# A change to a kernel

A Trainium2 kernel in raw Bass. Each change is traced through the code before it is run; then its result is given, and at the end why.

## The inputs

From the reference program:

~~~python
kernel_name = 'mk_recurrent_d1_jaxref_r8_c84225'
_drawn_inputs = setup_inputs
def setup_inputs(seed: int=0):
    np.random.seed(seed)
    _w = jnp.asarray
    def _L0_attn_setup():
        import jax, jax.numpy as jnp
        import numpy as np
        H = 16
        EPS = 1e-12
        def _l2norm(t):
            n = jnp.sqrt(jnp.sum(t * t, axis=-1, keepdims=True))
            return t / jnp.maximum(n, EPS)
        key = jax.random.key(seed)
        ks = jax.random.split(key, 7)
        B, L, D = (2, 256, 128)
        s = 0.02
        return {'x': jax.random.normal(ks[0], (B, L, D), dtype=jnp.float32), 'Wq': jax.random.normal(ks[1], (D, D), dtype=jnp.float32) * s, 'Wk': jax.random.normal(ks[2], (D, D), dtype=jnp.float32) * s, 'Wv': jax.random.normal(ks[3], (D, D), dtype=jnp.float32) * s, 'Wo': jax.random.normal(ks[4], (D, D), dtype=jnp.float32) * s, 'Wb': jax.random.normal(ks[5], (D, H), dtype=jnp.float32) * s, 'bb': jnp.zeros((H,), dtype=jnp.float32)}
    _L0_attn_in = _L0_attn_setup()
    def _L0_ffn_setup():
        import jax, jax.numpy as jnp
        import numpy as np
        B, S, D, F, E = (8, 128, 128, 512, 8)
        EPS = 1e-05
        key = jax.random.key(seed)
        ks = jax.random.split(key, 4)
        s = 0.02
        return {'input_features': jax.random.normal(ks[0], (B, S, D), jnp.float32), 'centroids': jax.random.normal(ks[1], (E, D), jnp.float32) * 0.1, 'ln_g': jnp.ones((E, D), jnp.float32), 'ln_b': jnp.zeros((E, D), jnp.float32), 'w1': jax.random.normal(ks[2], (E, D, F), jnp.float32) * s, 'b1': jnp.zeros((E, F), jnp.float32), 'w2': jax.random.normal(ks[3], (E, F, D), jnp.float32) * s, 'b2': jnp.zeros((E, D), jnp.float32)}
    _L0_ffn_in = _L0_ffn_setup()
    _d = {'L0_attn_x': _L0_attn_in['x'], 'L0_attn_Wq': _L0_attn_in['Wq'], 'L0_attn_Wk': _L0_attn_in['Wk'], 'L0_attn_Wv': _L0_attn_in['Wv'], 'L0_attn_Wo': _L0_attn_in['Wo'], 'L0_attn_Wb': _L0_attn_in['Wb'], 'L0_attn_bb': _L0_attn_in['bb'], 'L0_ffn_centroids': _L0_ffn_in['centroids'], 'L0_ffn_ln_g': _L0_ffn_in['ln_g'], 'L0_ffn_ln_b': _L0_ffn_in['ln_b'], 'L0_ffn_w1': _L0_ffn_in['w1'], 'L0_ffn_b1': _L0_ffn_in['b1'], 'L0_ffn_w2': _L0_ffn_in['w2'], 'L0_ffn_b2': _L0_ffn_in['b2']}
    _x0 = _d['L0_attn_x']
    _d['L0_attn_x'] = jax.random.normal(jax.random.fold_in(jax.random.key(seed), 1), (8, 512, 128), dtype=_x0.dtype)
    del _x0
    return _d
def setup_inputs(seed=0):
    import zlib
    import numpy as np
    out = dict(_drawn_inputs(seed))
    spreads = {'L0_attn_bb': (0.0, 0.746),
     'L0_ffn_ln_g': (1.0, 0.6),
     'L0_ffn_ln_b': (0.0, 0.8),
     'L0_ffn_b1': (0.0, 0.8),
     'L0_ffn_b2': (0.0, 0.586)}
    factors = {'L0_attn_Wb': 5.661, 'L0_ffn_centroids': 3.4, 'L0_ffn_w1': 6.354, 'L0_ffn_w2': 4.988}
    for name, (base, spread) in spreads.items():
        noise = np.random.default_rng([zlib.crc32(name.encode()), seed]).standard_normal(out[name].shape)
        drawn = base * np.exp(spread * noise) if base else spread * noise
        out[name] = jnp.asarray(drawn.astype(out[name].dtype))
    for name, factor in factors.items():
        out[name] = (out[name] * factor).astype(out[name].dtype)
    return out
~~~

## The kernel

This version passes the check below. Parts that the changes do not touch are left out, as marked.

~~~python
from contextlib import ExitStack
import concourse.bass as bass
from concourse import mybir
F32 = mybir.dt.float32
BF16 = mybir.dt.bfloat16
I32 = mybir.dt.int32
ALU = mybir.AluOpType
ACT = mybir.ActivationFunctionType
AX = mybir.AxisListType
P = 128
D = 128
H, DH = 16, 8
SEQS, SEQ = 8, 512
NT = SEQS * SEQ // P
TPS = SEQ // P
E, F = 8, 512
FC = F // P
TOKENS = NT * P
SLOTS = NT + E - 1
LEAD = 3
ALL = SLOTS + LEAD
KVW = DH * H * DH
BANK = 512
CQ, CK, CV, CB, CA = 0, D, 2 * D, 3 * D, 3 * D + H
PW = CA + E
RX, RALPHA, RSC1, RSH1, RSC2, RSH2, RS = 0, D, D + 1, D + 2, D + 3, D + 4, D + 5
HALF_ROW = RS
RW = 2 * HALF_ROW
LN_EPS = 1e-5
NORM_EPS2 = 1e-24
NOWHERE = 8192.0
RB = 3
RG = 12
EARLY = 6
FIRST = 3
def build(nc, x, wq, wk, wv, wo, wb, bb, cent, ln_g, ln_b, w1, b1, w2, b2, out):
    rows_dram = nc.dram_tensor("token_rows", (TOKENS, RW), F32).ap()
    first_dram = nc.dram_tensor("token_rows_first_units", (TOKENS, HALF_ROW), F32).ap()
    xt = x.rearrange("s (j p) d -> p (s j) d", p=P)
    out_rows = out.rearrange("s l d -> (s l) d")
    ctx = ExitStack()
    with ctx:
        def sb(name, shape, dt=F32):
            return ctx.enter_context(nc.sbuf_tensor(name, shape, dt))
        def sem(name):
            return ctx.enter_context(nc.semaphore(name))
        row = sb("row", [P, NT, RW])
        proj = sb("proj", [P, NT, PW])
        wcat = sb("wcat", [D, PW])
        wo_sb = sb("wo_sb", [D, D])
        small = sb("small", [(3 + FC) * E, D])
        gb = sb("gb", [D, 2 * E])
        bb_bc = sb("bb_bc", [P, H])
        w1_sb = sb("w1_sb", [D, E, F])
        w2_sb = sb("w2_sb", [P, E, FC, D])
        b1_sb = sb("b1_sb", [P, E, FC])
        b2_sb = sb("b2_sb", [1, E, D])
        w1s = [sb(f"w1s{i}", [D, F]) for i in range(2)]
        ones_row = sb("ones_row", [1, P])
        col = sb("col", [P, D])
        colhead = sb("colhead", [P, H, DH])
        pidx = sb("pidx", [P, 1])
        pidx_i = sb("pidx_i", [P, 1], I32)
        phead_i = sb("phead_i", [P, 1], I32)
        phead = sb("phead", [P, 1])
        pplus = sb("pplus", [P, 1])
        rev = sb("rev", [P, E])
        steps = sb("steps", [P, NT])
        tileno = sb("tileno", [P, NT])
        slotno = sb("slotno", [P, ALL])
        ident = sb("ident", [P, P])
        tri = sb("tri", [P, P])
        before = sb("before", [P, P], BF16)
        ones = sb("ones", [P, P], BF16)
        same_head = sb("same_head", [P, P])
        st1 = sb("st1", [P, NT, 6])
        st2 = sb("st2", [P, NT, 6])
        mean1 = sb("mean1", [P, NT])
        var1 = sb("var1", [P, NT])
        mean2 = sb("mean2", [P, NT])
        var2 = sb("var2", [P, NT])
        tmp = sb("tmp", [P, NT])
        kv = sb("kv", [P, 2, KVW])
        xs = [sb("xs", [P, TPS, D]), kv[:, 0, 0:TPS * D].rearrange("p (j c) -> p j c", j=TPS)]
        qk = xs[0][:, :, :].rearrange("p (i a) c -> p i (a c)", i=2)
        xT = sb("xT", [D, 2, P])
        m = sb("m", [P, KVW])
        sq = [z.rearrange("p (j c) -> p j c", j=TPS) for z in (m[:, :], kv[:, 1, :])]
        ss = sb("ss", [P, NT, 2, H])
        rnorm = sb("rnorm", [P, NT, 2, H])
        mx = sb("mx", [P, NT])
        mw = sb("mw", [P, NT])
        oh_all = sb("oh", [P, NT + 1, E], BF16)
        oh = oh_all[:, 0:NT, :]
        pe8 = [sb(f"pe8{i}", [P, 4 + E]) for i in range(2)]
        pos = sb("pos", [P, NT])
        pos_i = sb("pos_i", [P, NT], I32)
        pa_i = sb("pa_i", [P, NT], I32)
        pb_i = sb("pb_i", [P, NT], I32)
        pa = sb("pa", [P, NT])
        pb = sb("pb", [P, NT])
        inv = sb("inv", [P, 2, ALL])
        nothing = sb("nothing", [P, ALL])
        tok = sb("tok", [P, ALL])
        past = sb("past", [P, ALL])
        gidx = sb("gidx", [P, ALL], I32)
        uidx = sb("uidx", [P, EARLY], I32)
        sidx = sb("sidx", [P, ALL], I32)
        scmp = sb("scmp", [1, ALL, E - 1])
        sexp = sb("sexp", [1, ALL])
        sexp_i = sb("sexp_i", [1, ALL], I32)
        WORK = max(RB * (F + 5 * D), NT * (3 * H + 2 * E + P // 2 + 3 * ALL // 2))
        work = sb("work", [P, WORK])
        used = [0]
        def part(words):
            used[0] += words
            assert used[0] <= WORK
            return work[:, used[0] - words:used[0]]
        logit = part(NT * H).rearrange("p (n h) -> p n h", n=NT)
        tmp_n = part(NT * 2 * H).rearrange("p (n a h) -> p n a h", n=NT, a=2)
        eq = part(NT * E).rearrange("p (n e) -> p n e", n=NT)
        cmp = part(NT * E).rearrange("p (e n) -> p e n", e=E)
        ohb = part(NT * P // 2).bitcast(BF16).rearrange("p (n c) -> p n c", n=NT)
        oha = part(NT * 3 * ALL // 2).bitcast(BF16).rearrange("p (a n s) -> p a n s", n=NT, a=3)
        apart = tmp_n[:, 0:P // (2 * H), :, :].rearrange("p n a h -> p (n a h)")
        attn = sb("attn", [P, 2, D])
        state = sb("state", [P, TPS - 1, D])
        qT = sb("qT", [P, 2, P])
        aT = xT
        rg = proj
        used[0] = 0
        xl, xlT, y, sg, o = (part(RB * D).rearrange("p (r c) -> p r c", r=RB) for _ in range(5))
        hT = part(RB * F).rearrange("p (r c t) -> p r c t", r=RB, c=FC)
        xn = proj[:, RG:2 * RG, 0:D]
        u = kv[:, 0, 0:RB * D].rearrange("p (r c) -> p r c", r=RB)
        bank = ctx.enter_context(nc.psum_tensor("bank", [P, 8, BANK], F32))
        prefix = bank[:, 0:4, :].rearrange("p (i a) c -> p i (a c)", i=2)
        small_ps = bank[:, 6, 0:(3 + FC) * E]
        ranks_ps = bank[:, 6, 0:(NT + 1) * E]
        rank_ps, total_ps = ranks_ps[:, 0:NT * E], ranks_ps[:, NT * E:]
        inv_ps = bank[:, 7, 0:2 * ALL]
        st_ps = bank[:, 4, 0:D]
        qT_ps = bank[:, 5, 0:P]
        aT_ps = bank[:, 6, 0:P]
        s_ps = bank[:, 7, 0:D]
        hT_ps = [bank[:, i, :] for i in (0, 1)]
        xlT_ps = bank[:, 5, 0:P]
        y_ps = [bank[:, i, 0:D] for i in (6, 7)]
        names = """w_in small_in bb_in wo_in ffn_in iota_ok const_ok small_T small_ok dv
            st1_ok var1_ok sqrt1_ok scale1_ok xs_ok xs_act_ok st2_ok xT_ps_ok xT_ok pj_ps_ok pj_ok sq_ok
            sum_ok ss_ok ln2_ok logit_ok lnk_ok lnq_ok r2_ok sig_ok mx_ok alpha_ok pl bvs_ok q_scale_ok scalars_ok
            oh_ok rank_ok digits_ok valid_ok oneh_ok apart_ok ohb_ok inv_ok inv_read idx_ok
            bv_ok qn_ok kv_ok pre_ok m_ok red_ok qk_ok qT_ps_ok qT_ok st_ps_ok st_ok aT_ps_ok aT_ok s_ps_ok s_ok rows_x_out rows_out
            xn_ok xl_ok xlT_ps_ok xlT_ok w1_ok hT_ps_ok b1_ok hT_ok y_ps_ok z_ok u_ok sg_ok y2_ok o_ok o_free"""
        S = {n: sem(n) for n in names.split()}
        (w_in, small_in, bb_in, wo_in, ffn_in, iota_ok, const_ok, small_T, small_ok, dv,
         st1_ok, var1_ok, sqrt1_ok, scale1_ok, xs_ok, xs_act_ok, st2_ok, xT_ps_ok, xT_ok, pj_ps_ok, pj_ok, sq_ok,
         sum_ok, ss_ok, ln2_ok, logit_ok, lnk_ok, lnq_ok, r2_ok, sig_ok, mx_ok, alpha_ok, pl, bvs_ok, q_scale_ok, scalars_ok,
         oh_ok, rank_ok, digits_ok, valid_ok, oneh_ok, apart_ok, ohb_ok, inv_ok, inv_read, idx_ok,
         bv_ok, qn_ok, kv_ok, pre_ok, m_ok, red_ok, qk_ok, qT_ps_ok, qT_ok, st_ps_ok, st_ok, aT_ps_ok, aT_ok, s_ps_ok,
         s_ok, rows_x_out, rows_out,
         xn_ok, xl_ok, xlT_ps_ok, xlT_ok, w1_ok, hT_ps_ok, b1_ok, hT_ok, y_ps_ok, z_ok, u_ok, sg_ok, y2_ok,
         o_ok, o_free) = S.values()
        x_in = [sem(f"x_in{i}") for i in range(SEQS // 2)]
        gath = [sem(f"gath{i}") for i in range(RG)]
        scat = [sem(f"scat{i}") for i in range(RB)]
        def real(s):
            return not isinstance(s, int) or 0 <= s < SLOTS
        def ahead(eng, *values):
            return [v if isinstance(v, int) else eng.snap(v) for v in values]
        def slot_steps(eng, step, keep, ahead_by):
            known = {}
            def expert_of(s, k):
                if k not in known:
                    at = sexp_i[0:1, s:s + 1] if isinstance(s, int) else sexp_i[0:1, bass.ds(s, 1)]
                    known[k] = eng.value_load(at, min_val=0, max_val=E - 1)
                return known[k]
            for s in range(FIRST):
                step(s, s, 0, expert_of)
            carried = {k: eng.alloc_register(f"expert_{k}") for k in range(FIRST - keep, FIRST + ahead_by)}
            for k, reg in carried.items():
                eng.reg_mov(reg, expert_of(k, k))
            with eng.Fori(0, (SLOTS - FIRST) // RG) as it:
                known.clear()
                for k, reg in carried.items():
                    known[k] = eng.snap(reg, min_val=0, max_val=E - 1)
                for k in range(FIRST, FIRST + RG):
                    step(it * RG + k, k, it, expert_of)
                for k, reg in carried.items():
                    eng.reg_mov(reg, expert_of(it * RG + k + RG, k + RG))
            known.clear()
            for k, reg in carried.items():
                known[SLOTS - FIRST + k] = eng.snap(reg, min_val=0, max_val=E - 1)
            for s in range(SLOTS, SLOTS + FIRST):
                step(s, s, 0, expert_of)
        halves = slice(0, NT // 2), slice(NT // 2, NT)
        block = ctx.enter_context(nc.Block())
        @block.sync
        def _(sp):
            for i in range(SEQS // 2):
                two = slice(i * 2 * TPS, (i + 1) * 2 * TPS)
                sp.dma_start(row[:, two, RX:RX + D], xt[:, two, :]).then_inc(x_in[i], 16)
            sp.dma_start(bb_bc[:, :], bb.partition_broadcast(P)).then_inc(bb_in, 16)
            sp.wait_ge(w_in, 64)
            sp.dma_start(wo_sb[:, :], wo).then_inc(wo_in, 16)
            sp.dma_start(w1_sb[:, :, :], w1.rearrange("e d f -> d e f")).then_inc(ffn_in, 16)
            sp.dma_start(w2_sb[:, :, :, :], w2.rearrange("e (c p) d -> p e c d", p=P)).then_inc(ffn_in, 16)
            sp.dma_start(b2_sb[:, :, :], b2.unsqueeze(0)).then_inc(ffn_in, 16)
            sp.wait_ge(alpha_ok, 1)
            sp.wait_ge(scalars_ok, 1)
            sp.dma_start(first_dram.rearrange("(n p) c -> p n c", p=P), row[:, :, 0:RS]).then_inc(rows_x_out, 16)
            with sp.Fori(0, SEQS) as b:
                sp.wait_ge(s_ok, b * TPS + TPS)
                sp.dma_start(rows_dram[bass.ds(b * SEQ, SEQ), :].rearrange("(j p) c -> p j c", p=P),
                             row[:, bass.ds(b * TPS, TPS), :]).then_inc(rows_out, 16)
        @block.gpsimd
        def _(pool):
            g = nc.gpsimd
            def iota(ap, pattern, base=0, per_partition=0):
                return g.iota(ap, pattern, base=base, channel_multiplier=per_partition, allow_small_or_imprecise_dtypes=True)
            iota(pidx_i[:, :], [[0, 1]], per_partition=1)
            iota(col[:, :], [[1, D]])
            iota(pidx[:, :], [[0, 1]], per_partition=1)
            iota(pplus[:, :], [[0, 1]], base=1, per_partition=1)
            iota(colhead[:, :, :], [[1, H], [0, DH]])
            iota(rev[:, :], [[-1, E]], base=E)
            iota(steps[:, :], [[P, NT]])
            iota(tileno[:, :], [[1, NT]])
            iota(slotno[:, :], [[1, ALL]]).then_inc(iota_ok, 1)
            def squares(b, i, width):
                pool.wait_ge(pj_ok, b * TPS + TPS + TPS)
                pool.wait_ge(sum_ok, b + 1)
                p4 = proj[:, bass.ds(b * TPS, TPS), CQ:CQ + width]
                g.tensor_tensor(sq[i][:, :, 0:width], p4, p4, ALU.mult).then_inc(sq_ok, 1)
            with pool.Fori(0, SEQS // 2 - 1) as pair:
                for i in range(2):
                    squares(pair * 2 + i, i, 2 * D)
            squares(SEQS - 2, 0, 2 * D)
            squares(SEQS - 1, 1, D)
            pool.wait_ge(lnq_ok, 2)
            a_q, r_q, t_q = ss[:, :, 0, :], rnorm[:, :, 0, :], tmp_n[:, :, 0, :]
            g.tensor_tensor(t_q, r_q, r_q, ALU.mult).then_inc(pl, 1)
            pool.wait_ge(pl, 1)
            g.tensor_tensor(t_q, t_q, a_q, ALU.mult).then_inc(pl, 1)
            pool.wait_ge(pl, 2)
            g.tensor_scalar(t_q, t_q, -0.5, 1.5, ALU.mult, ALU.add).then_inc(pl, 1)
            pool.wait_ge(pl, 3)
            g.tensor_tensor(r_q, r_q, t_q, ALU.mult).then_inc(q_scale_ok, 1)
            pool.wait_ge(q_scale_ok, 1)
            def scale_values(b):
                v4 = proj[:, bass.ds(b * TPS, TPS), CV:CV + D].rearrange("p j (h e) -> p j h e", e=DH)
                g.tensor_tensor(v4, v4, rnorm[:, bass.ds(b * TPS, TPS), 1, :].unsqueeze(3).to_broadcast([P, TPS, H, DH]),
                                ALU.mult).then_inc(bv_ok, 1)
            def norm_queries(b):
                q4 = proj[:, bass.ds(b * TPS, TPS), CQ:CQ + D].rearrange("p j (h d) -> p j h d", d=DH)
                g.tensor_tensor(q4, q4, rnorm[:, bass.ds(b * TPS, TPS), 0, :].unsqueeze(3).to_broadcast([P, TPS, H, DH]),
                                ALU.mult).then_inc(qn_ok, 1)
# ... lines 258 to 276 left out
            scale_values(0)
            outer_products(0, True)
            with pool.Fori(1, SEQS - 1) as b:
                outer_products(b, True)
            outer_products(SEQS - 1, False)
            pool.wait_ge(rows_x_out, 16)
# ... lines 283 to 285 left out
            def gather(s, to, source, index):
                g.indirect_dma_start(rg[:, s % RG, to], None, source[:, :],
                                     bass.IndirectOffsetOnAxis(ap=index[:, s:s + 1], axis=0)).then_inc(gath[s % RG], 16)
            def write(s):
                if s >= 2:
                    pool.wait_ge(scat[(s - 2) % RB], 16 * ((s - 2) // RB) + 16)
                    pool.sem_inc(o_free, 1)
                pool.wait_ge(o_ok, s + 1)
                g.indirect_dma_start(out_rows[:, :], bass.IndirectOffsetOnAxis(ap=sidx[:, s:s + 1], axis=0),
                                     o[:, s % RB, :], None, bounds_check=TOKENS - 1,
                                     oob_is_err=False).then_inc(scat[s % RB], 16)
# ... lines 297 to 315 left out
        def _(act):
# ... lines 317 to 330 left out
            def rough_scale_1(i):
                n = halves[i]
                act.wait_ge(var1_ok, i + 1)
                a.activation(tmp[:, n], var1[:, n], ACT.Ln).then_inc(sqrt1_ok, 1)
                act.wait_ge(sqrt1_ok, 2 * i + 1)
                a.activation(row[:, n, RSC1], tmp[:, n], ACT.Exp, scale=-0.5).then_inc(sqrt1_ok, 1)
# ... lines 337 to 339 left out
            def xn_of(b, i, j):
                r = row[:, bass.ds(b * TPS + j, 1), :].rearrange("p o c -> p (o c)")
                a.activation(xs[i][:, j, :], r[:, RX:RX + D], ACT.Identity, bias=r[:, RSH1:RSH1 + 1],
                             scale=r[:, RSC1:RSC1 + 1]).then_inc(xs_act_ok, 1)
            def out_xT(c, j):
                act.wait_ge(xT_ps_ok, c)
                a.copy(xT[:, j % 2, :], bank[:, 4 + j % 2, 0:P]).then_inc(xT_ok, 1)
            def sequence(b, i, more_xn, more_xT):
                n = b * TPS
                c = ahead(act, *(n + j + 1 for j in range(TPS + 1)))
                if more_xn:
                    before_b = ahead(act, b)[0]
                for j in range(TPS):
                    if j < TPS - 1 or more_xT:
                        out_xT(c[j + 1], j + 1)
                    if j in (0, 1) and more_xn:
                        if j == 0:
                            act.wait_ge(st2_ok, before_b)
                        xn_of(b + 1, 1 - i, 2 + j)
                    act.wait_ge(pj_ps_ok, c[j])
                    a.copy(proj[:, bass.ds(n + j, 1), :], bank[:, j:j + 1, 0:PW]).then_inc(pj_ok, 1)
                    if j == 1 and isinstance(b, int) and b == 0:
                        rough_scale_1(1)
# ... lines 363 to 365 left out
            out_xT(1, 0)
            sequence(0, 0, False, True)
            act.wait_ge(scale1_ok, 2)
            with act.Fori(0, (SEQS - 2) // 2) as pair:
                for i in (1, 0):
                    sequence(pair * 2 + 2 - i, i, True, True)
            sequence(SEQS - 1, 1, False, False)
            act.wait_ge(ln2_ok, 1)
            a.activation(tmp[:, :], var2[:, :], ACT.Ln).then_inc(r2_ok, 1)
            act.wait_ge(r2_ok, 1)
            a.activation(row[:, :, RSC2], tmp[:, :], ACT.Exp, scale=-0.5).then_inc(r2_ok, 1)
            for i, done in ((1, lnk_ok), (0, lnq_ok)):
                act.wait_ge(ss_ok, 2 - i)
                a.activation(tmp_n[:, :, i, :], ss[:, :, i, :], ACT.Ln).then_inc(done, 1)
                act.wait_ge(done, 1)
                a.activation(rnorm[:, :, i, :], tmp_n[:, :, i, :], ACT.Exp, scale=-0.5).then_inc(done, 1)
            act.wait_ge(logit_ok, 1)
            a.activation(logit, logit, ACT.Sigmoid).then_inc(sig_ok, 1)
            act.wait_ge(mx_ok, 1)
            a.activation(row[:, :, RALPHA], mx[:, :], ACT.Sigmoid).then_inc(alpha_ok, 1)
            act.wait_ge(xT_ps_ok, NT)
            def out_s(n, c, r):
                act.wait_ge(s_ps_ok, c)
                a.copy(row[:, bass.ds(n, 1), RS:RS + D], s_ps.unsqueeze(1)).then_inc(s_ok, 1)
            def out_aT(c, r):
                act.wait_ge(aT_ps_ok, c)
                a.copy(aT[:, r, :], aT_ps).then_inc(aT_ok, 1)
            def stage(n, j):
                a.copy(qk[:, j % 2:j % 2 + 1, :], proj[:, bass.ds(n, 1), CQ:CQ + 2 * D]).then_inc(qk_ok, 1)
            def partition_one_hot(n):
                if not isinstance(n, int) or n:
                    act.wait_ge(ohb_ok, n)
                a.activation(apart, col[:, :], ACT.Square, bias=pb[:, bass.ds(n, 1)], scale=-1.0).then_inc(apart_ok, 1)
                act.wait_ge(apart_ok, n + 1)
                a.activation(ohb[:, bass.ds(n, 1), :].rearrange("p o c -> p (o c)"), apart, ACT.Relu, bias=1.0,
                             scale=-1.0).then_inc(ohb_ok, 1)
            def tiles(b, first, last):
                at = range(0 if first else -1, TPS)
                c = dict(zip(at, ahead(act, *(b * TPS + j for j in at))))
                g = ahead(act, *(b * (TPS - 1) + j for j in range(TPS)))
                for j in range(TPS):
                    n = b * TPS + j
                    if j:
                        act.wait_ge(qT_ps_ok, g[j])
                        a.copy(qT[:, j % 2, :], qT_ps).then_inc(qT_ok, 1)
                    if j >= 2 or not first:
                        out_s(n - 2, c[j - 1], j % 2)
                    if j >= 1 or not first:
                        out_aT(c[j], (j - 1) % 2)
                    if j == 0 and first:
                        act.wait_ge(st_ps_ok, 1)
                    if j < 2 or not last:
                        if j == 2:
                            act.wait_ge(qn_ok, b + 2)
                        stage(n + 2, j)
                    if j == 1 and first:
                        act.wait_ge(valid_ok, 1)
                        a.activation(oha[:, 2, :, :], oha[:, 0, :, :], ACT.Copy, scale=pplus[:, 0:1]).then_inc(oneh_ok, 1)
                    if first and j >= 2:
                        partition_one_hot(j - 2)
                    elif not first and not last:
                        at = 2 + (b - 1) * (TPS + 1) + j + (j > 2)
                        partition_one_hot(at)
                        if j == 2:
                            partition_one_hot(at + 1)
            act.wait_ge(qn_ok, 1)
            stage(0, 0)
            stage(1, 1)
            tiles(0, True, False)
            with act.Fori(1, SEQS - 1) as b:
                tiles(b, False, False)
            tiles(SEQS - 1, False, True)
            out_s(NT - 2, NT - 1, 0)
            out_aT(NT, (NT - 1) % 2)
            out_s(NT - 1, NT, 1)
            act.wait_ge(idx_ok, 1)
            def layernorm_1(s, k, rounds):
                r, n = k % RG, rounds + k // RG
                split = r < EARLY and not (isinstance(n, int) and n == 0)
                act.wait_ge(gath[r], n * 16 + 16 + (16 if split else 0))
                rows = rg[:, r, :]
                a.activation(xn[:, r, :], rows[:, RX:RX + D], ACT.Identity, bias=rows[:, RSH1:RSH1 + 1],
                             scale=rows[:, RSC1:RSC1 + 1]).then_inc(xn_ok, 1)
            def layernorm_2(s, k):
                act.wait_ge(xn_ok, s + 1)
                rows = rg[:, k % RG, :]
                a.activation(xl[:, k % RB, :], xn[:, k % RG, :], ACT.Identity, bias=rows[:, RSH2:RSH2 + 1],
                             scale=rows[:, RSC2:RSC2 + 1]).then_inc(xl_ok, 1)
            def gain_and_shift(s, k, e):
                act.wait_ge(xlT_ps_ok, s + 1)
                a.activation(xlT[:, k % RB, :], xlT_ps, ACT.Identity, bias=gb[:, bass.ds(e + E, 1)],
                             scale=gb[:, bass.ds(e, 1)]).then_inc(xlT_ok, 1)
            for s in range(3):
                layernorm_1(s, s, 0)
                if s < 2:
                    layernorm_2(s, s)
            gain_and_shift(0, 0, act.value_load(sexp_i[0:1, 0:1], min_val=0, max_val=E - 1))
            def step(s, k, rounds, expert_of):
                if real(s - 1):
                    act.wait_ge(b1_ok, s)
                    a.activation(hT[:, (k - 1) % RB, :, :], hT[:, (k - 1) % RB, :, :], ACT.Relu).then_inc(hT_ok, 1)
                if real(s):
                    layernorm_2(s + 2, k + 2)
                if real(s - 2):
                    act.wait_ge(z_ok, s - 1)
                    a.activation(sg[:, (k - 2) % RB, :], y[:, (k - 2) % RB, :], ACT.Sigmoid).then_inc(sg_ok, 1)
                if real(s):
                    gain_and_shift(s + 1, k + 1, expert_of(s + 1, k + 1))
                    expert_of(s + 2, k + 2)
                    layernorm_1(s + 3, k + 3, rounds)
            slot_steps(act, step, 0, 2)
        @block.tensor
        def _(pe):
            t = nc.tensor
            pe.wait_ge(const_ok, 1)
            pe.wait_ge(small_in, 64)
            t.transpose(small_ps, small[:, :], ident[0:(3 + FC) * E, 0:(3 + FC) * E]).then_inc(small_T, 1)
            pe.wait_ge(small_ok, 1)
            pe.wait_ge(w_in, 64)
            def turn_xn(i, j):
                t.transpose(bank[:, 4 + j % 2, 0:P], xs[i][:, j, :], ident[:, :]).then_inc(xT_ps_ok, 1)
            def sequence(b, i, more):
                n = b * TPS
                c = ahead(pe, *(n + j + 1 for j in range(TPS)))
                a2, a3, s2 = ahead(pe, 2 * b + 1, 2 * b + 2, b + 2)
                for j in range(TPS):
                    if j == 1:
                        pe.wait_ge(xs_act_ok, a2)
                    if j == 2:
                        pe.wait_ge(xs_act_ok, a3)
                    if j < TPS - 1:
                        turn_xn(i, j + 1)
                    elif more:
                        pe.wait_ge(xs_ok, s2)
                        turn_xn(1 - i, 0)
                    pe.wait_ge(xT_ok, c[j])
                    pe.wait_ge(pj_ok, c[j])
                    t.matmul(bank[:, j, 0:PW], xT[:, j % 2, :], wcat[:, :], start=True, stop=True).then_inc(pj_ps_ok, 1)
            pe.wait_ge(xs_ok, 1)
            turn_xn(0, 0)
            with pe.Fori(0, SEQS // 2 - 1) as pair:
                for i in range(2):
                    sequence(pair * 2 + i, i, True)
            sequence(SEQS - 2, 0, True)
            sequence(SEQS - 1, 1, False)
            pe.wait_ge(oh_ok, 1)
            oh2 = oh_all[:, :, :].rearrange("p n e -> p (n e)")
            t.matmul(ranks_ps, before[:, :], oh2, start=True, stop=False)
            for back in range(1, NT + 1):
                last = t.matmul(ranks_ps[:, back * E:], ones[:, :], oh2[:, 0:(NT + 1 - back) * E], start=False,
                                stop=(back == NT))
            last.then_inc(rank_ok, 1)
            pe.wait_ge(wo_in, 16)
            def turn_output(j, c, g):
                pe.wait_ge(red_ok, c[j + 1])
                if not isinstance(c[j], int) or c[j] > 1:
                    pe.wait_ge(aT_ok, c[j - 1])
                if j % TPS == 0:
                    t.transpose(aT_ps, attn[:, j % 2, :], ident[:, :]).then_inc(aT_ps_ok, 1)
                else:
                    t.matmul(aT_ps, attn[:, j % 2, :], ident[:, :], start=True, stop=False)
                    pe.wait_ge(qT_ok, g[j])
                    pe.wait_ge(st_ok, g[j])
                    t.matmul(aT_ps, state[:, j % TPS - 1, :], qT[:, j % 2, :], start=False, stop=True).then_inc(aT_ps_ok, 1)
            def output_product(j, c):
                pe.wait_ge(aT_ok, c[j])
                if not isinstance(c[j], int) or c[j] > 1:
                    pe.wait_ge(s_ok, c[j - 1])
                t.matmul(s_ps, aT[:, j % 2, :], wo_sb[:, :], start=True, stop=True).then_inc(s_ps_ok, 1)
            def tiles(b, first, last):
                at = range(-2, TPS + 1) if first else range(-3, TPS + 1)
                c = dict(zip(at, ahead(pe, *(b * TPS + j + 1 for j in at))))
                g = {j: s for j, s in zip(range(TPS), ahead(pe, *(b * (TPS - 1) + j for j in range(TPS))))}
                g[-1] = g[0]
                for j in range(TPS):
                    def sums(half):
                        return t.matmul(prefix[:, j % 2, half * BANK:(half + 1) * BANK], tri[:, :],
                                        kv[:, j % 2, half * BANK:(half + 1) * BANK], start=True, stop=True)
                    pe.wait_ge(kv_ok, c[j])
                    if j >= 2 or not first:
                        pe.wait_ge(m_ok, c[j - 2])
                    sums(0)
                    pe.wait_ge(qk_ok, c[j])
                    if j:
                        if j > 1 or not first:
                            pe.wait_ge(qT_ok, g[j - 1])
                        t.transpose(qT_ps, qk[:, j % 2, 0:D], ident[:, :]).then_inc(qT_ps_ok, 1)
                    sums(1).then_inc(pre_ok, 1)
                    if j < TPS - 1:
                        if j or not first:
                            pe.wait_ge(st_ok, g[j])
                        t.matmul(st_ps, qk[:, j % 2, D:2 * D],
                                 proj[:, bass.ds(b * TPS + j, 1), CV:CV + D].rearrange("p o c -> p (o c)"), start=(j == 0),
                                 stop=True, skip_group_check=True).then_inc(st_ps_ok, 1)
                    if j == 0 and last:
                        pe.wait_ge(inv_read, 1)
                    if j >= 2 or not first:
                        output_product(j - 2, c)
                    if j or not first:
                        turn_output(j - 1, c, g)
            tiles(0, True, False)
            with pe.Fori(1, SEQS - 1) as b:
                tiles(b, False, False)
            pe.wait_ge(oneh_ok, 2)
            pe.wait_ge(ohb_ok, NT)
            pe.wait_ge(s_ok, (SEQS - 1) * TPS - 2)
            for n in range(NT):
                last = t.matmul(inv_ps, ohb[:, n, :], oha[:, 1:3, n, :], start=(n == 0), stop=(n == NT - 1))
            last.then_inc(inv_ok, 1)
            tiles(SEQS - 1, False, True)
            c = {j: (SEQS - 1) * TPS + j + 1 for j in range(TPS + 1)}
            g = {j: (SEQS - 1) * (TPS - 1) + j for j in range(TPS)}
            turn_output(TPS - 1, c, g)
            output_product(TPS - 2, c)
            output_product(TPS - 1, c)
            pe.wait_ge(ffn_in, 48)
            def transpose_x(s, k):
                pe.wait_ge(xl_ok, s + 1)
                t.transpose(xlT_ps, xl[:, k % RB, :], ident[:, :]).then_inc(xlT_ps_ok, 1)
            transpose_x(0, 0)
            def step(s, k, rounds, expert_of):
                if real(s):
                    pe.wait_ge(xlT_ok, s + 1)
                    pe.wait_ge(w1_ok, s + 1)
                    for c in range(FC):
                        last = t.matmul(hT_ps[k % 2][:, c * P:(c + 1) * P], w1s[k % 2][:, c * P:(c + 1) * P],
                                        xlT[:, k % RB, :], start=True, stop=True)
                    last.then_inc(hT_ps_ok, 1)
                    transpose_x(s + 1, k + 1)
                if real(s - 1):
                    e = expert_of(s - 1, k - 1)
                    if real(s - 3):
                        pe.wait_ge(z_ok, s - 2)
                    t.matmul(y_ps[(k - 1) % 2], ones_row[:, :], b2_sb[:, bass.ds(e, 1), :].rearrange("p o d -> p (o d)"),
                             start=True, stop=False)
                    pe.wait_ge(hT_ok, s)
                    for c in range(FC):
                        last = t.matmul(y_ps[(k - 1) % 2], hT[:, (k - 1) % RB, c, :],
                                        w2_sb[:, bass.ds(e, 1), c, :].rearrange("p o d -> p (o d)"),
                                        start=False, stop=(c == FC - 1))
                    last.then_inc(y_ps_ok, 1)
                if real(s):
                    expert_of(s, k)
            slot_steps(pe, step, 1, 0)
        @block.vector
        def _(dve):
            v = nc.vector
            chain = [0]
            def link(ins, meanwhile=None):
                chain[0] += 1
                ins.then_inc(dv, 1)
                if meanwhile:
                    meanwhile()
                dve.wait_ge(dv, chain[0])
            dve.wait_ge(iota_ok, 1)
            v.memset(ones[:, :], 1.0)
            v.memset(ones_row[:, :], 1.0)
            v.memset(row[:, :, RS + D:RW], 0.0)
            v.memset(oh_all[:, NT, :], 0.0)
            for z in pe8:
                v.memset(z[:, :], 0.0)
            link(v.tensor_single_scalar(phead_i[:, :], pidx_i[:, :], 3, ALU.arith_shift_right))
            v.tensor_scalar(tri[:, :], col[:, :], pidx[:, 0:1], None, ALU.is_ge)
            v.tensor_scalar(before[:, :], col[:, :], pidx[:, 0:1], None, ALU.is_gt)
            v.tensor_scalar(ident[:, :], col[:, :], pidx[:, 0:1], None, ALU.is_equal).then_inc(const_ok, 1)
            link(v.tensor_copy(phead[:, :], phead_i[:, :]))
            v.tensor_scalar(same_head[:, :], colhead[:, :, :].rearrange("p h d -> p (h d)"), phead[:, 0:1], None, ALU.is_equal)
            dve.sem_inc(sum_ok, 2)
            def mean_and_variance(st, mean, var, tmp, meanwhile=None):
                v.tensor_tensor(mean, st[:, :, 1], st[:, :, 4], ALU.add)
                v.tensor_tensor(tmp, st[:, :, 1], st[:, :, 4], ALU.subtract)
                link(v.tensor_tensor(var, st[:, :, 2], st[:, :, 5], ALU.add), meanwhile)
                v.tensor_scalar(mean, mean, 0.5, None, ALU.mult)
                v.scalar_tensor_tensor(tmp, tmp, 0.25, tmp, ALU.mult, ALU.mult)
                link(v.tensor_scalar(var, var, 1.0 / D, LN_EPS, ALU.mult, ALU.add), meanwhile)
                return v.tensor_tensor(var, var, tmp, ALU.add)
            def newton(r, a_, t_, meanwhile=None):
                link(v.tensor_tensor(t_, r, r, ALU.mult), meanwhile)
                link(v.scalar_tensor_tensor(t_, t_, -0.5, a_, ALU.mult, ALU.mult), meanwhile)
                return v.scalar_tensor_tensor(r, t_, 1.5, r, ALU.add, ALU.mult)
            taken = [0]
            def statistics_of_x():
                n = taken[0]
                taken[0] += 1
                if n % (2 * TPS) == 0:
                    dve.wait_ge(x_in[n // (2 * TPS)], 16)
                return v.bn_stats(st1[:, n, :], row[:, n, RX:RX + D])
            def scale_1(i, meanwhile=None):
                n = halves[i]
                mean_and_variance(st1[:, n, :], mean1[:, n], var1[:, n], tmp[:, n], meanwhile).then_inc(var1_ok, 1)
                if meanwhile:
                    meanwhile()
                    meanwhile()
                dve.wait_ge(sqrt1_ok, 2 * i + 2)
                link(newton(row[:, n, RSC1], var1[:, n], tmp[:, n], meanwhile), meanwhile)
                v.scalar_tensor_tensor(row[:, n, RSH1], mean1[:, n], -1.0, row[:, n, RSC1], ALU.mult,
                                       ALU.mult).then_inc(scale1_ok, 1)
                dve.wait_ge(scale1_ok, i + 1)
            for _ in range(NT // 2):
                last = statistics_of_x()
            link(last)
            scale_1(0, statistics_of_x)
            def xn_of(b, i):
                for j in range(2):
                    r = row[:, bass.ds(b * TPS + j, 1), :].rearrange("p o c -> p (o c)")
                    last = v.tensor_scalar(xs[i][:, j, :], r[:, RX:RX + D], r[:, RSC1:RSC1 + 1], r[:, RSH1:RSH1 + 1],
                                           ALU.mult, ALU.add)
                last.then_inc(xs_ok, 1)
            def statistics(b, i, count, count_act):
                dve.wait_ge(xs_ok, count)
                for j in range(TPS):
                    if j == 2:
                        dve.wait_ge(xs_act_ok, count_act)
                    last = v.bn_stats(st2[:, bass.ds(b * TPS + j, 1), :].rearrange("p o c -> p (o c)"), xs[i][:, j, :])
                last.then_inc(st2_ok, 1)
            def squared_norms(b, i, count):
                dve.wait_ge(sq_ok, count)
                v.tensor_reduce(ss[:, bass.ds(b * TPS, TPS), :, :].rearrange("p j a h -> p j (a h)"),
                                sq[i].rearrange("p j (h d) -> p j h d", d=DH), AX.X, ALU.add).then_inc(sum_ok, 1)
            xn_of(0, 0)
            xn_of(1, 1)
            while taken[0] < NT:
                last = statistics_of_x()
            link(last)
            scale_1(1)
            for b in range(2):
                statistics(b, b, b + 1, 2 * b + 2)
            with dve.Fori(0, (SEQS - 2) // 2) as pair:
                for i in range(2):
                    b = pair * 2 + 2 + i
                    turned, b0, b1, a1 = ahead(dve, (b - 1) * TPS, b - 1, b + 1, b * 2 + 2)
                    dve.wait_ge(xT_ps_ok, turned)
                    dve.wait_ge(st2_ok, b0)
                    xn_of(b, i)
                    statistics(b, i, b1, a1)
                    squared_norms(b - 2, i, b0)
            dve.wait_ge(st2_ok, SEQS)
            mean_and_variance(st2, mean2[:, :], var2[:, :], tmp[:, :]).then_inc(ln2_ok, 1)
            def clamp(part):
                return v.tensor_scalar(part, part, NORM_EPS2, None, ALU.max)
            done = (SEQS - 2) * TPS
            dve.wait_ge(sum_ok, SEQS)
            clamp(ss[:, 0:done, :, :].rearrange("p n a h -> p (n a h)"))
            squared_norms(SEQS - 2, 0, SEQS - 1)
            dve.wait_ge(pj_ok, NT + TPS)
            k4 = proj[:, NT - TPS:NT, CK:CK + D]
            link(v.tensor_tensor(sq[1][:, :, D:2 * D], k4, k4, ALU.mult))
            def last_sums(half):
                link(v.tensor_reduce(ss[:, NT - TPS:NT, half, :],
                                     sq[1][:, :, half * D:(half + 1) * D].rearrange("p j (h d) -> p j h d", d=DH), AX.X, ALU.add))
                clamp(ss[:, done:NT, half, :]).then_inc(ss_ok, 1)
            dve.wait_ge(sum_ok, SEQS + 1)
            last_sums(1)
# ... lines 719 to 724 left out
            def over_tiles(ap):
                return ap.unsqueeze(1).to_broadcast([P, NT, E])
            def over_experts(ap):
                return ap.unsqueeze(2).to_broadcast([P, NT, E])
# ... lines 729 to 764 left out
            def slot_experts():
                link(v.tensor_tensor(scmp[:, :, :], slotno[0:1, :].unsqueeze(2).to_broadcast([1, ALL, E - 1]),
                                     pe8[es][0:1, 4:4 + E - 1].unsqueeze(1).to_broadcast([1, ALL, E - 1]), ALU.is_ge))
                link(v.tensor_reduce(sexp[:, :], scmp[:, :, :], AX.X, ALU.add))
                v.tensor_copy(sexp_i[:, :], sexp[:, :])
# ... lines 770 to 810 left out
            def take_w1(s, k, e):
                v.tensor_copy(w1s[k % 2][:, :], w1_sb[:, bass.ds(e, 1), :].rearrange("p o f -> p (o f)")).then_inc(w1_ok, 1)
            take_w1(0, 0, dve.value_load(sexp_i[0:1, 0:1], min_val=0, max_val=E - 1))
            def step(s, k, rounds, expert_of):
                done, r, ga = real(s - 2), (k - 2) % RB, (k - 2) % RG
                if real(s):
                    expert_of(s + 1, k + 1)
                if done:
                    dve.wait_ge(y_ps_ok, s - 1)
                    v.scalar_tensor_tensor(y[:, r, :], y_ps[(k - 2) % 2], rg[:, ga, RALPHA:RALPHA + 1], xn[:, ga, :],
                                           ALU.mult, ALU.add).then_inc(z_ok, 1)
                if real(s):
                    take_w1(s + 1, k + 1, expert_of(s + 1, k + 1))
                if done:
                    dve.wait_ge(z_ok, s - 1)
                    if ga < EARLY:
                        dve.wait_ge(gath[ga], (rounds + (k - 2) // RG) * 16 + 32)
                    v.tensor_tensor(u[:, r, :], y[:, r, :], rg[:, ga, RS:RS + D], ALU.mult).then_inc(u_ok, 1)
                if real(s):
                    e = expert_of(s, k)
                    dve.wait_ge(hT_ps_ok, s + 1)
                    v.tensor_tensor(hT[:, k % RB, :, :], hT_ps[k % 2].rearrange("p (c t) -> p c t", c=FC),
                                    b1_sb[:, bass.ds(e, 1), :].rearrange("p o c -> p (o c)").unsqueeze(2).to_broadcast([P, FC, P]),
                                    ALU.add).then_inc(b1_ok, 1)
                    expert_of(s + 2, k + 2)
                if done:
                    dve.wait_ge(sg_ok, s - 1)
                    dve.wait_ge(u_ok, s - 1)
                    v.tensor_tensor(u[:, r, :], u[:, r, :], sg[:, r, :], ALU.mult).then_inc(y2_ok, 1)
                    dve.wait_ge(y2_ok, s - 1)
                    dve.wait_ge(o_free, s - 1)
                    v.tensor_tensor(o[:, r, :], u[:, r, :], rg[:, ga, RX:RX + D], ALU.add).then_inc(o_ok, 1)
            slot_steps(dve, step, 0, 2)
_INS = ["L0_attn_x", "L0_attn_Wq", "L0_attn_Wk", "L0_attn_Wv", "L0_attn_Wo", "L0_attn_Wb", "L0_attn_bb",
        "L0_ffn_centroids", "L0_ffn_ln_g", "L0_ffn_ln_b", "L0_ffn_w1", "L0_ffn_b1", "L0_ffn_w2", "L0_ffn_b2"]
def kernel(**inputs):
# ... lines 847 to 851 left out
    for name in _INS:
        a = _np.ascontiguousarray(inputs[name])
        arrays[f"in_{name}"] = a
        args.append(nc.dram_tensor(f"in_{name}", a.shape, mybir.dt.from_np(a.dtype), kind="ExternalInput").ap())
    args.append(nc.dram_tensor("out_dram", (SEQS, SEQ, D), F32, kind="ExternalOutput").ap())
# ... lines 857 to 860 left out
~~~

## The check

Each version is built for the chip and then run in the instruction-level simulator with its race detector on. The run must end, and the outputs must be finite and agree with the reference within bounds. A version can fail by a data race, a semaphore race, a deadlock, NaN or inf, wrong values, a read of memory that it has not written, or a refusal by the build. The simulator fills memory that was never written with NaN and refuses most reads of bytes that still belong to an earlier tile.

## Change 1, to the kernel above

~~~diff
--- before.py
+++ after.py
@@ -477,9 +477,14 @@
         @block.tensor
         def _(pe):
             t = nc.tensor
+            def stay_awake(products, spare=7):
+                for _ in range(products):
+                    t.matmul(bank[:, spare, 0:P], ident[:, :], ident[:, :], start=True, stop=True)
             pe.wait_ge(const_ok, 1)
+            stay_awake(8)
             pe.wait_ge(small_in, 64)
             t.transpose(small_ps, small[:, :], ident[0:(3 + FC) * E, 0:(3 + FC) * E]).then_inc(small_T, 1)
+            stay_awake(12)
             pe.wait_ge(small_ok, 1)
             pe.wait_ge(w_in, 64)
             def turn_xn(i, j):
@@ -508,6 +513,7 @@
                     sequence(pair * 2 + i, i, True)
             sequence(SEQS - 2, 0, True)
             sequence(SEQS - 1, 1, False)
+            stay_awake(24)
             pe.wait_ge(oh_ok, 1)
             oh2 = oh_all[:, :, :].rearrange("p n e -> p (n e)")
             t.matmul(ranks_ps, before[:, :], oh2, start=True, stop=False)
@@ -515,6 +521,7 @@
                 last = t.matmul(ranks_ps[:, back * E:], ones[:, :], oh2[:, 0:(NT + 1 - back) * E], start=False,
                                 stop=(back == NT))
             last.then_inc(rank_ok, 1)
+            stay_awake(14)
             pe.wait_ge(wo_in, 16)
             def turn_output(j, c, g):
                 pe.wait_ge(red_ok, c[j + 1])
@@ -578,11 +585,13 @@
             turn_output(TPS - 1, c, g)
             output_product(TPS - 2, c)
             output_product(TPS - 1, c)
+            stay_awake(8, 3)
             pe.wait_ge(ffn_in, 48)
             def transpose_x(s, k):
                 pe.wait_ge(xl_ok, s + 1)
                 t.transpose(xlT_ps, xl[:, k % RB, :], ident[:, :]).then_inc(xlT_ps_ok, 1)
             transpose_x(0, 0)
+            stay_awake(4, 3)
             def step(s, k, rounds, expert_of):
                 if real(s):
                     pe.wait_ge(xlT_ok, s + 1)
@@ -591,6 +600,7 @@
                         last = t.matmul(hT_ps[k % 2][:, c * P:(c + 1) * P], w1s[k % 2][:, c * P:(c + 1) * P],
                                         xlT[:, k % RB, :], start=True, stop=True)
                     last.then_inc(hT_ps_ok, 1)
+                    expert_of(s, k)
                     transpose_x(s + 1, k + 1)
                 if real(s - 1):
                     e = expert_of(s - 1, k - 1)
@@ -604,8 +614,6 @@
                                         w2_sb[:, bass.ds(e, 1), c, :].rearrange("p o d -> p (o d)"),
                                         start=False, stop=(c == FC - 1))
                     last.then_inc(y_ps_ok, 1)
-                if real(s):
-                    expert_of(s, k)
             slot_steps(pe, step, 1, 0)
         @block.vector
         def _(dve):
~~~

### Trace

1. The diff, hunk by hunk.
   - Hunk 1: defines `stay_awake`, which issues `ident`×`ident` matmuls into `bank[:, spare, 0:P]` (bank 7 by default), and calls it with 8 after `const_ok` and with 12 after the `small_T` transpose.
   - Hunk 2: 24 products into bank 7 before the wait on `oh_ok`.
   - Hunk 3: 14 into bank 7 after `rank_ok`.
   - Hunk 4: 8 into bank 3 after the last `output_product`, and 4 into bank 3 after `transpose_x(0, 0)`.
   - Hunks 5 and 6: `expert_of(s, k)` on the tensor queue moves from the end of `step` to just after the `hT_ps_ok` increment.

2. Operand legality. `ident` is [128,128] F32 in SBUF, for both stationary and moving operands. The output is 128 fp32 columns, 512 bytes of one 2 KiB bank. Each product has `start=True, stop=True`, so no group stays open and old bits do not matter. `ident` is written by the vector `is_equal` that carries `.then_inc(const_ok, 1)`, and `pe.wait_ge(const_ok, 1)` stands before the first product. No printed line writes `ident` again.

3. Does anything else use bank 7 during the first two calls? `small_ps` is bank 6, the xT transposes use banks 4 and 5, and projections use banks 0 to 3. The named bank 7 users are `inv_ps`, `s_ps` and `y_ps[1]`, all produced later on this same queue. The scalar copy of `small_ps` may overlap the 12 products, but it reads bank 6, a different bank.

4. The 24 products: scalar copies of banks 0 to 3 may still be running from `sequence(SEQS - 1, 1, False)`. Bank 7 is not among them. The 14 products: the vector side may be reading bank 6 after `rank_ok`. The ranks group ended at `back == NT`, and in any case it lies in another bank.

5. Could these leftovers spoil a later bank 7 result? The first later write is `output_product(0, c)` with `start=True` over columns 0 to 127. `inv_ps` spans 2*42 = 84 columns and starts with `start=(n == 0)`. Both overwrite. The Trainium skill's TensorE page says matmuls start and complete in program order, so a spare product cannot land after them. The scalar copy of `s_ps` waits for `s_ps_ok`, which no spare product increments.

6. Bank 3 is the sharper place. `prefix` covers banks 0 to 3; odd tiles use banks 2 and 3. The last tile is j = 3 of sequence 7, so its sums land in banks 2 and 3 and the vector side reads them into `m`. Is that read finished before `stay_awake(8, 3)`? In-stream, `m_ok` is awaited only two tiles later, and there is no later tile.

7. The closing path: before the spare products stands `turn_output(TPS - 1, c, g)`, which does `pe.wait_ge(red_ok, c[j + 1])`, with c[4] = 28+4+1 = 33. That is one above the tile count of 32; for tile 0 the wait is c[1] = 2, so the count runs one ahead throughout. The increments of `red_ok` are left out. Yet this wait guards the transpose of `attn[:, 1, :]` for tile 31, which is the reduction of `m`, and `m` comes from `prefix`. The read of bank 3 is therefore upstream of the awaited reduction by data flow.

8. After that, FFN banks are 0 and 1 (`hT_ps`), 5 (`xlT_ps`), 6 and 7 (`y_ps`). Bank 3 has no reader or writer but the spare products. The scalar copy of `s_ps` for tile 31 may overlap, in bank 7 only.

9. The moved load: `slot_steps(pe, step, 1, 0)` carries keys range(2, 3), key 2 only. Prologue: s=0 loads key 0; s=1 loads 1 and uses cached 0; s=2 loads 2 and uses 1. `reg_mov` stores key 2. Loop body (3 trips, (39-3)/12): key 2 is a snap; k=3 loads 3 and uses 2; k=8 loads 8 and uses 7; k=14 loads 14 and uses 13. The closing `reg_mov` asks for key 14, already cached. Epilogue: `known[38]` is set; s=39 skips `real(s)` and uses key 38; s=40 and 41 use none.

10. Is `sexp_i` ready at the earlier read? Step 0 waits on `xlT_ok` and `w1_ok` at 1 before its matmuls. `take_w1(0, 0, ...)` itself follows the vector load of `sexp_i`, and the scalar chain to `xlT_ok` follows `idx_ok`. Both waits precede the moved load. The load count is unchanged; two values are live together for one step, a small growth in registers.

11. Deadlock: no wait or increment is added or removed, and the spare products wait on nothing. No other engine needs the moved load.

12. Weighing: no fault found. The riskiest access is the bank 3 write after tile 31, closed by `pe.wait_ge(red_ok, c[j + 1])` in `turn_output`, though the reading lines are not printed. The forecast is that this version passes.

Verdict before the run: it passes the check (chance of passing: 94 in 100).

### Result

The version passed the check.

## Why change 1 passed

A near version failed with a data race:

~~~text
PsumBankConflict: PSUM bank conflict (core 0): Activation READ(bank) and the earlier PE WRITE(bank) both use PSUM bank 7, partitions 0-31, and nothing orders them: the earlier instruction is PE instruction #396 and engine Activation is only synchronized with PE instructions through #388.
Prior Instruction I-2326 :  PE Matmult out=[dt.float32@bank_set+3584:[[4096, 128], [1, 128]]] in=[dt.float32@ident_set:[[128, 128], [1, 128]], dt.float32@ident_set:[[128, 128], [1, 128]]] start_tensor_calc=True stop_tensor_calc=True tile_size=(128, 128) tile_position=(0, 0) 
[cut]
~~~

From that version to this one:

~~~diff
--- before.py
+++ after.py
@@ -136,5 +136,4 @@
         bank = ctx.enter_context(nc.psum_tensor("bank", [P, 8, BANK], F32))
         prefix = bank[:, 0:4, :].rearrange("p (i a) c -> p i (a c)", i=2)
-        spare_ps = bank[:, 7, 0:P]
         small_ps = bank[:, 6, 0:(3 + FC) * E]
         ranks_ps = bank[:, 6, 0:(NT + 1) * E]
@@ -479,7 +478,7 @@
         def _(pe):
             t = nc.tensor
-            def stay_awake(products):
+            def stay_awake(products, spare=7):
                 for _ in range(products):
-                    t.matmul(spare_ps, ident[:, :], ident[:, :], start=True, stop=True)
+                    t.matmul(bank[:, spare, 0:P], ident[:, :], ident[:, :], start=True, stop=True)
             pe.wait_ge(const_ok, 1)
             stay_awake(8)
@@ -587,5 +586,5 @@
             output_product(TPS - 2, c)
             output_product(TPS - 1, c)
-            stay_awake(8)
+            stay_awake(8, 3)
             pe.wait_ge(ffn_in, 48)
             def transpose_x(s, k):
@@ -593,5 +592,5 @@
                 t.transpose(xlT_ps, xl[:, k % RB, :], ident[:, :]).then_inc(xlT_ps_ok, 1)
             transpose_x(0, 0)
-            stay_awake(4)
+            stay_awake(4, 3)
             def step(s, k, rounds, expert_of):
                 if real(s):
~~~

The place that could most easily have broken is `stay_awake(8, 3)` after `output_product(TPS - 1, c)`. That product's result sits in `s_ps`, which is `bank[:, 7, 0:D]`. The scalar engine copies it out in `out_s(NT - 1, NT, 1)` after waiting for `s_ps_ok`, and the tensor queue does not wait for that last copy before the spare products.

The near version called `stay_awake(8)` there with `spare_ps = bank[:, 7, 0:P]`. Its message reports an Activation read and a PE `ident`×`ident` write in bank 7, with Activation synchronized only through #388 and the write at #396. The difference of eight fits the eight products. Counted through the printed tensor code, the last `output_product` is the 388th matmul or transpose, so #396 is the last of the eight products, and the reader, which has waited only for that product's `s_ps_ok`, is this last `s_ps` copy.

Here the argument 3 moves the products to bank 3. Its last contents are the `prefix` sums of tile 31. `pe.wait_ge(red_ok, c[j + 1])` in `turn_output` stands before them, though the lines that read `prefix` and raise `red_ok` are left out.

The rule is in the message and in the Trainium skill's PSUM page: two engines may not access one bank in the same partitions unless something orders them. The earlier spare products stay in bank 7, before any `s_ps` or `inv_ps` use.

On a chip. No chip run of this version is shown, and a pass in the simulator leaves that open.

The trace in hindsight. The forecast was right. Step 8 decided it: the `s_ps` copy of tile 31 may overlap the spare products, but it is in bank 7 and they are in bank 3. The near run confirms that such an overlap in bank 7 is caught. Recounted: 84 columns for `inv_ps`, c[4] = 33, three trips, key 38 after the loop; all hold.

Step 3's "scalar copy of `small_ps`" and step 4's vector reads of bank 6 rest on left-out lines; only the bank number matters to them. Steps 6 and 7 rest on the left-out readers of `prefix` and increments of `red_ok`; the pass settles that doubt for the simulator only. The moved `expert_of(s, k)` raised no failure.

To carry over. When filler matmuls are added to keep the tensor engine busy, list for each call site which engine may still be reading the chosen PSUM bank, and find the tensor-side wait that follows that read; an increment that starts the reader does not show that it finished.
